# A change to a kernel

A Trainium2 kernel in raw Bass. Each change is traced through the code before it is run; then its result is given, and at the end why.

## The inputs

From the reference program:

~~~python
kernel_name = 'mk_decoder_preln_d1_seqx_r8_d9ac2f'
~~~

The reference program's inputs, by name, type and shape:

~~~text
x: float32 [1, 1024, 128]
ctx_768: float32 [1, 6404, 96]
L0_attn_Wqvk: float32 [128, 384]
L0_attn_Wo: float32 [128, 128]
L0_xattn_Wq: float32 [128, 128]
L0_xattn_bq: float32 [128]
L0_xattn_Wk: float32 [96, 128]
L0_xattn_bk: float32 [128]
L0_xattn_Wv: float32 [96, 128]
L0_xattn_bv: float32 [128]
L0_xattn_Wo: float32 [128, 128]
L0_xattn_bo: float32 [128]
L0_ffn_router_w: float32 [128, 8]
L0_ffn_router_b: float32 [8]
L0_ffn_W1: float32 [8, 128, 512]
L0_ffn_b1: float32 [8, 512]
L0_ffn_W2: float32 [8, 512, 128]
L0_ffn_b2: float32 [8, 128]
~~~

## The kernel

This version passes the check below. Parts that the changes do not touch are left out, as marked.

~~~python
# ... lines 1 to 3 stand in the diff
F32 = mybir.dt.float32
F32R = mybir.dt.float32r
BF16 = mybir.dt.bfloat16
I32 = mybir.dt.int32
U32 = mybir.dt.uint32
ACT = mybir.ActivationFunctionType
ALU = mybir.AluOpType
AX = mybir.AxisListType
SEQ, D = 1024, 128
H = 16
HD = D // H
KV, C = 6404, 96
P = 128
NBLK = SEQ // P
HALF = 512
NHALF = SEQ // HALF
KT = KV // P
TAIL = KV - KT * P
QUADS, LANES = 4, 4
ROWS = 32
COPIES = 4
PARTS = 2
Q_SIGNS = (-1.0, 1.0, -1.0, 1.0)
K_SIGNS = (-1.0, -1.0, 1.0, 1.0)
VC = HD + 1
E, FF = 8, 512
# ... lines 30 to 35 stand in the diff
SLACK = 1.02
FINITE = 1e30
CLAMP = 10000.0
SIDE_BANK = 6
OUT_BANK = 7
SLOTS = 15
FFN_RING = 4
LAG = 2
CHUNK = 4
KRING = 3
CT_RING = 4
NCHUNK = -(-KV // (CHUNK * P))
PIECES = ((0, 13), (13, 26), (26, 38), (38, 50))
PIECE = 13 * P
PIECE_RING = 5
# ... lines 51 to 64 left out
def self_plan():
    banks, batches = [], []
    for half in range(NHALF):
        for two in range(0, QUADS, 2):
            base = len(banks)
            full = [[(two + g, t, half, q0, n, col) for g, t, q0, n, col in bank] for bank in SELF_BANKS[half]]
            banks += [(r, pieces) for pieces in full for r in range(LANES)]
            for g, order in enumerate(SELF_SUMS[half]):
                for i, (n, piece) in enumerate(order):
# ... lines 74 to 129 stand in the diff
FIRST_HALF = unit_ends(0)[QUADS - 1][3] + BATCH_LAG[0] + 1
def piece_of(t):
    return next(n for n, (a, b) in enumerate(PIECES) if a <= t < b)
# ... lines 133 to 137 left out
TAIL_AT = (10, 37)
NORMS_AT, COLUMNS_AT = 42, 45
CLEAR_AT = 52
# ... lines 141 to 148 stand in the diff
        def sb(name, shape, dt=F32):
            return stack.enter_context(nc.sbuf_tensor(name, shape, dt))
        def sem(name):
            return stack.enter_context(nc.semaphore(name))
        x_sb = sb("x_sb", [P, NBLK, D])
        xn = sb("xn", [P, NBLK, D])
        xnT = sb("xnT", [P, SEQ])
        attnT = sb("attnT", [P, SEQ])
        heads = sb("heads", [P, SEQ // 32, QUADS, HD])
# ... lines 158 to 167 stand in the diff
        ktail_quads = sb("ktail_quads", [P, QUADS * (P + LANES * TAIL)], F32R)
        v_ctx = sb("v_ctx", [P, H, KT + 1, VC])
        v_self = sb("v_self", [P, H, NBLK, VC])
        v_gen = sb("v_gen", [P, KT + 1, VC])
        k_ring = sb("k_ring", [P, PIECE_RING * PIECE], F32R)
# ... lines 173 to 176 left out
        probs = sb("probs", [P, SLOTS, HALF])
        gate_rows = probs[:, FFN_RING:FFN_RING + 2, :]
        hidden = probs[:, 0:FFN_RING, :]
        ptail = sb("ptail", [P, SEQ])
# ... lines 181 to 184 left out
        wq_sb = sb("wq_sb", [D, D])
# ... lines 186 to 190 left out
        bq_quads = sb("bq_quads", [P, QUADS])
        bo_rows = sb("bo_rows", [P, D])
        rw_sb = sb("rw_sb", [D, E])
        rb_sb = sb("rb_sb", [E, 1])
        b1_rows = sb("b1_rows", [E * NF, P])
        b1_sb = sb("b1_sb", [P, E * NF])
# ... lines 197 to 203 stand in the diff
        row_no = sb("row_no", [P, 1], I32)
        row_bit = sb("row_bit", [P, 2], I32)
        low = sb("low", [P, 2])
        q_sign = sb("q_sign", [P, 1])
        spread = v_self[:, :, :, :].rearrange("p h t c -> p (h t c)")[0:PARTS * E, 0:E * P]
# ... lines 209 to 251 left out
        psum = stack.enter_context(nc.psum_tensor("psum", [P, 8, HALF], F32))
        def bank(b):
            return psum[:, b, :]
        ks_dram = nc.dram_tensor("ks_parts", (H * ROWS, SEQ), F32).ap()
        qs_dram = nc.dram_tensor("qs_parts", (H * ROWS, SEQ), F32).ap()
        kc_dram = nc.dram_tensor("kc_parts", (PARTS, D, KV), F32).ap()
        qc_dram = nc.dram_tensor("qc_parts", (H * ROWS, SEQ), F32).ap()
        heads_dram = nc.dram_tensor("heads_gen", (H, SEQ, HD), F32).ap()
        s = {}
# ... lines 261 to 269 stand in the diff
            "pool_step spread_made kctx_stored0 kctx_stored1 kctx_stored2 ktail_made "
            "k_loaded0 k_loaded1 k_loaded2 k_loaded3 k_loaded4"
        ).split():
            s[name] = sem(name)
# ... lines 274 to 284 stand in the diff
        tiles_of = (NBLK, KT)
        def choose(eng, ph, fast, general):
            eng.wait_ge(s["bounded_made"], ph + 1)
            within = eng.value_load(bounded[0:1, ph:ph + 1], min_val=0, max_val=1)
            eng.cond(within, fast, general)
# ... lines 290 to 293 left out
        def _(sp):
# ... lines 295 to 306 left out
            sp.dma_start(ctail[:, :], ctx[0, KT * P:KV, :]).then_inc(s["ctail_loaded"], 16)
# ... lines 308 to 328 left out
            for n in range(KRING):
                sp.wait_ge(s[f"kctx_stored{n}"], 16 * len(range(n, NCHUNK, KRING)))
            def load_piece(load):
                g, n = load // len(PIECES) % QUADS, load % len(PIECES)
                a, b = PIECES[n]
                slot = load % PIECE_RING
                for r in range(LANES):
                    h = LANES * g + r
                    for j in range(COPIES):
                        row = ROWS * r + HD * j
                        sp.dma_start(k_ring[row:row + HD, slot * PIECE:slot * PIECE + (b - a) * P].bitcast(F32),
# ... lines 340 to 345 stand in the diff
                sp.sem_inc(G[ph]["stored"], 16)
                with sp.Fori(0, H) as h:
                    sp.wait_ge(G[ph]["round"], h * NBLK + 1)
                    if ph == 0:
                        sp.dma_start(k_gen[0].bitcast(F32), k_dram[bass.ds(h * ROWS, ROWS), :]).then_inc(G[0]["kq"], 16)
                    else:
                        for j in range(COPIES):
                            sp.dma_start(k_gen[1][HD * j:HD * j + HD, :].bitcast(F32),
                                         k_dram[j // 2, bass.ds(h * HD, HD), :]).then_inc(G[1]["kq"], 16)
# ... lines 355 to 369 left out
            def self_scored():
                sp.wait_ge(L[0]["qk_done"], n_groups(0))
            def load_general_self():
                sp.wait_ge(s["qkquad_split"], 4 * QUADS)
                store_parts(0, ks_dram, k_self)
                store_parts(0, qs_dram, q_all[:, :, :])
                sp.wait_ge(G[0]["parts"], 32)
                general_head_loop(0, ks_dram, qs_dram)
# ... lines 378 to 396 stand in the diff
                sp.wait_ge(G[1]["parts"], 16)
                general_head_loop(1, kc_dram, qc_dram)
            choose(sp, 1, lambda: sp.nop(), load_general_cross)
            out_v = out[0].rearrange("(b p) d -> p b d", p=P)
            for hf in range(NHALF):
                sp.wait_ge(s["out_done"], hf + 1)
                sp.dma_start(out_v[:, 4 * hf:4 * hf + 4, :], result[:, 4 * hf:4 * hf + 4, :]).then_inc(s["out_stored"], 16)
            sp.wait_ge(s["out_stored"], 16 * NHALF)
        @block.gpsimd
        def _(pool):
            made = {}
            def after(ins, what="pool_step"):
                made[what] = made.get(what, 0) + 1
                ins.then_inc(s[what], 1)
                pool.wait_ge(s[what], made[what])
            after(pool.memset(ident[:, :], 0.0))
            after(pool.affine_select(out=ident[:, :], in_=ident[:, :], compare_op=ALU.not_equal, fill=1.0, base=0,
                               pattern=[[-1, P]], channel_multiplier=1), "ident_made")
            after(pool.iota(row_no[:, :], pattern=[[0, 1]], base=0, channel_multiplier=1), "rows_made")
            after(pool.memset(w1_region[C:C + 1, 0:CT_RING * CHUNK * P], 1.0), "ones_made")
            after(pool.memset(ctailT[C:C + 1, :, :], 1.0), "ones_made")
# ... lines 418 to 426 stand in the diff
                                         pattern=[[-width, n]], channel_multiplier=1))
                after(pool.affine_select(out=t[:, :], in_=t[:, :], compare_op=ALU.is_ge, fill=0.0, base=width - 1,
                                   pattern=[[width, n]], channel_multiplier=-1), "consts_made")
            after(pool.memset(share[:, :], 1.0 / KV), "consts_made")
            after(pool.memset(ktail_quads[:, :].bitcast(F32), 0.0), "consts_made")
            for e in range(E):
                after(pool.memset(expert_no[:, :, e], float(e)), "consts_made")
            v_all = (v_self, v_ctx)
            n_v = (NBLK, KT + 1)
            def nothing_to_load():
                pool.nop()
            def load_v_general(ph):
                if ph == 0:
                    pool.memset(mask_wide, 0.0).then_inc(G[0]["tail"], 1)
                    pool.wait_ge(G[0]["tail"], 1)
                    pool.affine_select(out=mask_wide, in_=mask_wide, compare_op=ALU.is_ge, fill=MASKED, base=SEQ - P,
                                       pattern=[[-1, 2 * SEQ - P]], channel_multiplier=1).then_inc(G[0]["mask"], 1)
                    pool.wait_ge(G[0]["mask"], 1)
                with pool.Fori(0, H) as h:
                    pool.wait_ge(G[ph]["round"], h * NBLK + 1)
                    pool.tensor_copy(v_gen[:, 0:n_v[ph], :],
                                     v_all[ph][:, bass.ds(h, 1), :, :].rearrange("p a t c -> p (a t) c"))\
                        .then_inc(G[ph]["v"], 1)
# ... lines 450 to 456 stand in the diff
                after(pool.affine_select(out=spread, in_=spread, compare_op=ALU.not_equal, fill=1.0,
                                         base=-E * part, pattern=[[-1, E], [0, P]], channel_multiplier=1))
            pool.wait_ge(s["vctx_done"], NCHUNK)
            pool.wait_ge(s["tail_done"], 1)
# ... lines 461 to 467 stand in the diff
                act.activation(dst, src, ACT.Copy).then_inc(done, n)
            def norm_transposed(hf, sem, n):
                act.wait_ge(s["normT_ps"], n)
                evac(xnT[:, hf * HALF:(hf + 1) * HALF], bank(hf), s[sem])
            def quad_weights(which, w, signs, done):
                for j in range(COPIES):
                    act.activation(w_quads[:, which, :, :, j, :], w.rearrange("p (g r d) -> p g r d", g=QUADS, r=LANES),
                                   ACT.Copy, scale=signs[j]).then_inc(done, 1)
# ... lines 476 to 478 left out
            def self_squares(n):
                act.wait_ge(s["qkself_ps"], n + 1)
                here = slice(n // 2 * HALF, (n // 2 + 1) * HALF)
                act.activation((sq_q, sq_k)[n % 2][:, here], bank(QK_BANKS[n]), ACT.Square).then_inc(s["sq_self"], 1)
# ... lines 483 to 502 left out
            for hf in range(NHALF):
# ... lines 504 to 506 left out
                act.wait_ge(s["vself_ps"], hf + 1)
                evac(v_self[:, :, 4 * hf:4 * hf + 4, 0:HD].rearrange("p h t d -> p t h d"),
                     bank(6 + hf).rearrange("p (t h d) -> p t h d", t=4, h=H), s["vself_done"])
            for m in range(4 * QUADS):
                act.wait_ge(s["qkquad_ps"], m + 1)
                if m >= 2:
                    act.wait_ge(s["qkquad_split"], m - 1)
                evac(high[:, m % 2, :].bitcast(F32R), bank(QK_BANKS[m % 4]), s["qkquad_high"])
            ctx_transposed(2)
            for c in range(1, NCHUNK):
                ctx_keys(c)
# ... lines 518 to 528 stand in the diff
                                   scale=SC[ph]).then_inc(L[ph]["exp_done"], 1)
                    for hf in range(NHALF):
# ... lines 531 to 537 stand in the diff
                nc_, keys = chunks_of[ph], keys_of[ph]
                with act.Fori(0, H) as h:
                    with act.Fori(0, NBLK) as b:
# ... lines 541 to 556 left out
            for n in range(KRING):
                act.wait_ge(s[f"kctx_stored{n}"], 16 * len(range(n, NCHUNK, KRING)))
# ... lines 559 to 591 left out
        def _(dve):
            made = {}
            def step(ins, what="dve_step"):
                made[what] = made.get(what, 0) + 1
                ins.then_inc(s[what], 1)
                dve.wait_ge(s[what], made[what])
# ... lines 598 to 675 left out
            dve.wait_ge(s["consts_made"], N_CONSTS)
            dve.wait_ge(s["vctx_ps"], NCHUNK)
# ... lines 678 to 680 left out
            dve.tensor_copy(v_ctx[0:H * TAIL, :, KT, HD], tail_rows[:, :]).then_inc(s["tail_done"], 1)
# ... lines 682 to 691 left out
            def residual(base, hf, src):
                dve.wait_ge(s["proj_ps"], base + hf + 1)
# ... lines 694 to 696 left out
            def rows_turned(hf):
                dve.wait_ge(s["normT_ps"], 2 + hf + 1)
                dve.tensor_copy(xnT[:, hf * HALF:(hf + 1) * HALF], bank(SIDE_BANK)).then_inc(s["normT_done"], 1)
            def query_squares(hf):
                dve.wait_ge(s["qcross_ps"], hf + 1)
                step(dve.tensor_scalar(x_plain, bank(SIDE_BANK), bq_sb[:, 0:1], None, ALU.add), "qquad_step")
                step(dve.tensor_tensor(sq_x[:, hf * HALF:(hf + 1) * HALF], x_plain, x_plain, ALU.mult), "sq_cross")
            def query_parts(m):
                g, hf = m % QUADS, m // QUADS
                dve.wait_ge(s["qquad_ps"], m + 1)
                dve.tensor_scalar(x_high.bitcast(F32R), bank(SIDE_BANK), bq_quads[:, g:g + 1], None, ALU.add)
                step(dve.tensor_scalar(x_low, bank(SIDE_BANK), bq_quads[:, g:g + 1], low[:, 0:1], ALU.add, ALU.mult),
                     "qquad_step")
# ... lines 710 to 716 stand in the diff
                def unit(n):
                    g, hf, batches, _ = ends[n]
                    dve.wait_ge(L[ph]["pv_batches"], batches)
                    dve.transpose(turned[:, hf, :], bank(OUT_BANK)).then_inc(L[ph][f"turned{hf}"], 1)
                    kept[hf] += 1
                    dve.wait_ge(L[ph][f"turned{hf}"], kept[hf])
                    got = turned[:, hf, :].rearrange("p (c v) -> p c v", v=32)
                    dve.reciprocal(rden[:, hf, :], got[:, :, HD]).then_inc(L[ph][f"rden{hf}"], 1)
                    dve.wait_ge(L[ph][f"rden{hf}"], kept[hf])
                    nb = HALF // 32
                    dve.tensor_tensor(heads[:, hf * nb:(hf + 1) * nb, g, :], got[:, :, 0:HD],
                                      rden[:, hf, :].unsqueeze(2).to_broadcast([P, nb, HD]),
                                      ALU.mult).then_inc(L[ph]["kept"], 1)
# ... lines 730 to 744 stand in the diff
                        if group in beside:
                            beside[group]()
                while n < len(ends):
                    unit(n)
# ... lines 749 to 755 stand in the diff
                    ins.then_inc(G[ph]["dve"], 1)
                    dve.wait_ge(G[ph]["dve"], n * per_round + steps_in_round[0])
# ... lines 758 to 765 left out
                with dve.Fori(0, H) as h:
                    with dve.Fori(0, NBLK) as b:
# ... lines 768 to 771 left out
                        for c in range(nc_):
# ... lines 773 to 775 left out
                            if ph == 0:
                                at = b * -P + ((NBLK - 1) * P + c * HALF)
                                ins = dve.scalar_tensor_tensor(raw(c, w), src, scale, mask_wide[:, bass.ds(at, w)],
# ... lines 779 to 783 left out
                        if ph == 1:
                            for c in range(nc_):
                                w = min(HALF, keys - c * HALF)
                                ins = dve.tensor_tensor(turned[:, 0, 0:w], raw(c, w), raw(c, w), ALU.not_equal)
# ... lines 788 to 850 left out
            before = dict(made)
# ... lines 852 to 858 left out
            choose(dve, 0, lambda: normalise(0, first_half), general_self)
            heads_turned(1)
            dve.wait_ge(s["ktail_loaded"], 16 * LANES * COPIES)
            dve.tensor_tensor(ktail_quads[:, :].rearrange("p (g x) -> p g x", g=QUADS)[:, :, 0:LANES * TAIL]
                              .rearrange("p g (r t) -> p g r t", r=LANES),
# ... lines 864 to 869 stand in the diff
            normalise_rows(1)
            rows_turned(1)
# ... lines 872 to 894 left out
            dve.tensor_tensor(gap[:, :], top[:, :, 1], top[:, :, 0], ALU.subtract).then_inc(s["gap_done"], 1)
# ... lines 896 to 923 left out
        def _(pe):
            def transpose_norm(hf, n, dst):
                pe.wait_ge(s["norm_done"], n)
                for b in range(4 * hf, 4 * hf + 4):
                    mm = pe.transpose(bank(dst)[:, b % 4 * P:(b % 4 + 1) * P], xn[:, b, :], ident[:, :])
# ... lines 929 to 956 left out
            def transpose_ctx(c):
                if c >= 4:
                    pe.wait_ge(s["ctxT_done"], c - 1)
                for t in range(c * CHUNK, min((c + 1) * CHUNK, KT)):
# ... lines 961 to 963 left out
                    mm = pe.transpose(bank(ctxT_bank(c))[0:C, t % CHUNK * P:(t % CHUNK + 1) * P], ctx_sb[:, t, :], ident[:, :])
                if c == NCHUNK - 1:
                    pe.wait_ge(s["ctail_loaded"], 16)
                    at = KT * P - c * CHUNK * P
                    mm = pe.transpose(bank(ctxT_bank(c))[0:C, at:at + TAIL], ctail[:, :], ident[0:TAIL, 0:TAIL])
                mm.then_inc(s["ctxT_ps"], 1)
            def project_ctx(c):
# ... lines 971 to 977 left out
                for t in range(c * CHUNK, min((c + 1) * CHUNK, KT)):
                    at = t % CHUNK * P
                    mm = pe.matmul(bank(4 + c % 2)[:, t % CHUNK * D:(t % CHUNK + 1) * D], ctxT[:, c % CT_RING, at:at + P],
                                   wv_sb[:, :], start=True, stop=True)
                if c == NCHUNK - 1:
                    pe.wait_ge(s["ctailT_done"], 1)
                    mm = pe.matmul(bank(4 + c % 2)[0:H * TAIL, 2 * D:3 * D], ctailT[:, :, :].rearrange("c h t -> c (h t)"),
                                   wv_sb[:, :], start=True, stop=True)
                mm.then_inc(s["vctx_ps"], 1)
# ... lines 987 to 1000 left out
            pe.wait_ge(s["wself_quads"], 2 * COPIES)
            self_quads()
            pe.wait_ge(s["qkquad_split"], 4 * QUADS)
            transpose_ctx(2)
            for c in range(1, NCHUNK):
# ... lines 1006 to 1008 left out
                if c == 1:
                    pe.wait_ge(s["consts_made"], N_CONSTS)
                    pe.wait_ge(s["sq_self"], 4)
                    pe.wait_ge(s["vself_done"], 2)
                    for n, src in enumerate((sq_q, sq_k)):
                        for b in range(NBLK):
                            mm = norms(src, b * P, bank(6), (n * NBLK + b) * H)
                    mm.then_inc(s["norms_self"], 1)
# ... lines 1017 to 1019 left out
            pe.wait_ge(s["sq_ctx"], NCHUNK)
            pe.wait_ge(s["bounded_made"], 1)
# ... lines 1022 to 1031 stand in the diff
                        if ph == 0:
                            keys = k_self[rows, g, t * P:(t + 1) * P]
# ... lines 1034 to 1052 stand in the diff
                        elif ph == 1:
                            pe.wait_ge(s["attnT_done"], 2)
                        turned_of[hf] += 1
# ... lines 1056 to 1076 stand in the diff
                    done = group - BATCH_LAG[ph]
                    if ph == 0 and done in MASKED_GROUPS:
                        pe.wait_ge(L[0]["masked"], masks_through(done))
# ... lines 1080 to 1085 stand in the diff
                        beside[group]()
                if n < len(batches):
                    pe.wait_ge(L[0]["masked"], len(MASKED_GROUPS))
                while n < len(batches):
                    sum_batch(n)
                    n += 1
            def general(ph):
                nc_, keys, n_tiles = chunks_of[ph], keys_of[ph], tiles_of[ph]
                pe.sem_inc(G[ph]["round"], 1)
                with pe.Fori(0, H) as h:
                    with pe.Fori(0, NBLK) as b:
                        n = h * NBLK + b
                        pe.wait_ge(G[ph]["kq"], (h + 1) * (16, 16 * COPIES)[ph])
# ... lines 1099 to 1108 left out
                        def turn(c):
# ... lines 1110 to 1114 left out
                            for t in range(4 * c, min(4 * c + 4, n_tiles)):
                                mm = pe.transpose(bank(2 + c % 2)[:, t % 4 * P:(t % 4 + 1) * P],
                                                  raw(c)[:, t % 4 * P:(t % 4 + 1) * P], ident[:, :])
                            if ph == 1 and c == nc_ - 1:
                                at = n_tiles % 4 * P
                                mm = pe.transpose(bank(2 + c % 2)[0:H * TAIL, at:at + P],
# ... lines 1121 to 1124 left out
                        for c in range(nc_):
                            pe.wait_ge(G[ph]["turned"], n * nc_ + c + 1)
                            for t in range(4 * c, min(4 * c + 4, n_tiles)):
                                last = ph == 0 and t == n_tiles - 1
                                mm = pe.matmul(bank(6)[:, 0:VC], turned[:, c % 2, t % 4 * P:(t % 4 + 1) * P],
                                               v_gen[:, t, :], start=(t == 0), stop=last)
                            if ph == 1 and c == nc_ - 1:
                                at = n_tiles % 4 * P
                                mm = pe.matmul(bank(6)[:, 0:VC], turned[0:H * TAIL, c % 2, at:at + P],
# ... lines 1134 to 1286 left out
def kernel(**inputs):
# ... lines 1288 to 1292 left out
    for name in _NAMES:
        a = np.ascontiguousarray(inputs[name])
        arrays[f"in_{name}"] = a
        args.append(nc.dram_tensor(f"in_{name}", a.shape, mybir.dt.from_np(a.dtype), kind="ExternalInput").ap())
# ... lines 1297 to 1300 left out
~~~

## The check

Each version is built for the chip and then run in the instruction-level simulator with its race detector on. The run must end, and the outputs must be finite and agree with the reference within bounds. A version can fail by a data race, a semaphore race, a deadlock, NaN or inf, wrong values, a read of memory that it has not written, or a refusal by the build. The simulator fills memory that was never written with NaN and refuses most reads of bytes that still belong to an earlier tile.

## Change 1, to the kernel above

~~~diff
--- before.py
+++ after.py
@@ -1,3 +1,4 @@
+import math
 from contextlib import ExitStack
 import concourse.bass as bass
 from concourse import mybir
@@ -30,6 +31,11 @@
 NF = FF // P
 SELF_SCALE = float(D) ** -0.5
 CROSS_SCALE = float(HD) ** -0.5
+LN2 = math.log(2.0)
+QUERY_SCALE = CROSS_SCALE / LN2
+ROUND = 1.5 * 2.0 ** 23
+LEAD = -0.0013276471992752258
+POWERS = (-753.2122192382812, 522.0867309570312, -180.93753051757812, 41.80864715576172, -7.287735462188721)
 EPS = 1e-5
 MASKED = -1e30
 BOUND = 60.0
@@ -74,56 +80,123 @@
                     batches.append((two + g, half, i == 0, i == len(order) - 1,
                                     [(base + n * LANES + r, full[n][piece]) for r in range(LANES)]))
     return banks, batches
+VECTOR_TILES = (2, 14, 26, 38)
+VECTOR_LAG = 10
 def cross_plan():
-    banks, batches = [], []
-    for half in range(NHALF):
-        for g in range(QUADS):
-            for t in range(KT):
-                at = len(banks)
-                piece = (g, t, half, 0, HALF, 0)
-                banks += [(r, [piece]) for r in range(LANES)]
-                batches.append((g, half, t == 0, False, [(at + r, piece) for r in range(LANES)]))
-            batches.append((g, half, False, True, None))
-    return banks, batches
-def score_groups(runs, slot):
+    units = [(half, g) for half in range(NHALF) for g in range(QUADS)]
+    return [(half, g, [(t, n > 0 and t in VECTOR_TILES) for t in range(KT)]) for n, (half, g) in enumerate(units)]
+def score_groups(banks, sizes, slot):
     groups, at = [], 0
-    for left, sizes in runs:
-        n = 0
-        while left:
-            w = min(sizes[n % 2], left)
-            slot = slot if slot + w <= SLOTS else 0
-            groups.append((at, w, n % 2 * sizes[0], slot))
-            slot, at, left, n = slot + w, at + w, left - w, n + 1
+    while at < len(banks):
+        w = min(sizes[len(groups) % 2], len(banks) - at)
+        slot = slot if slot + w <= SLOTS else 0
+        groups.append((banks[at:at + w], len(groups) % 2 * sizes[0], slot, False))
+        slot, at = slot + w, at + w
     return groups, slot
-PLANS = (self_plan(), cross_plan())
-SELF_GROUPS, NEXT_SLOT = score_groups(((len(PLANS[0][0]), (3, 3)),), 0)
-BESIDE = 198
-CROSS_GROUPS, _ = score_groups(((BESIDE, (3, 3)), (len(PLANS[1][0]) - BESIDE, (4, 3))), NEXT_SLOT)
+def cross_groups(slot):
+    groups, batches = [], []
+    waiting, n = [], 0
+    half_full = []
+    pending = []
+    group_of = {}
+    def emit(sizes, flush=False):
+        nonlocal slot, n
+        while half_full:
+            w = sizes[n % 2]
+            mine = 1 if waiting else 0
+            if len(half_full) < w - mine and not flush:
+                return
+            act = [half_full.pop(0) for _ in range(min(w - mine, len(half_full)))]
+            slot = slot if slot + len(act) <= SLOTS else 0
+            for bank in act:
+                group_of[bank] = len(groups)
+            here = list(act)
+            if mine:
+                group_of[waiting[0]] = len(groups)
+                here.append(waiting.pop(0))
+            groups.append((here, n % 2 * sizes[0], slot, bool(mine)))
+            slot, n = slot + len(act), n + 1
+    for unit, (half, g, tiles) in enumerate(cross_plan()):
+        for t, vector in tiles:
+            sizes = (3, 3) if unit == 0 else (4, 3)
+            if unit == 1 and t == 0:
+                emit((3, 3), True)
+                n = 0
+            (waiting if vector else half_full).extend((r, g, t, half) for r in range(LANES))
+            emit(sizes)
+    emit((4, 3), True)
+    for unit, (half, g, tiles) in enumerate(cross_plan()):
+        order = []
+        for t, vector in tiles:
+            ready = max(group_of[r, g, t, half] for r in range(LANES))
+            order.append((ready + (VECTOR_LAG if vector else 0), t, vector))
+        last = max(ready for ready, t, vector in order if not vector)
+        order = sorted((min(ready, last), vector, t) for ready, t, vector in order)
+        for i, (ready, vector, t) in enumerate(order):
+            batches.append((g, half, i == 0, False, t, ready, vector))
+        batches.append((g, half, False, True, None, last, False))
+    return groups, batches, group_of
+SELF_BANK_LIST, SELF_BATCHES = self_plan()
+SELF_GROUPS, NEXT_SLOT = score_groups(SELF_BANK_LIST, (3, 3), 0)
+CROSS_GROUPS, CROSS_BATCHES, CROSS_GROUP_OF = cross_groups(NEXT_SLOT)
 GROUPS = (SELF_GROUPS, CROSS_GROUPS)
-GROUP_OF = [[n for n, (_, w, _, _) in enumerate(groups) for _ in range(w)] for groups in GROUPS]
+SELF_AT = [(n, i) for n, (here, _, _, _) in enumerate(SELF_GROUPS) for i in range(len(here))]
+VECTOR_WORK = [(unit, g, half, t, [CROSS_GROUP_OF[r, g, t, half] for r in range(LANES)])
+               for unit, (half, g, tiles) in enumerate(cross_plan()) for t, vector in tiles if vector]
 BATCH_LAG = (1, 0)
 def n_groups(ph):
     return len(GROUPS[ph])
-def place(ph, at):
-    first, _, psum, slot = GROUPS[ph][GROUP_OF[ph][at]]
-    return psum + at - first, slot + at - first
+def scalar_banks(ph, group):
+    here, _, _, vector = GROUPS[ph][group]
+    return len(here) - vector
+def slot_of(bank):
+    group = CROSS_GROUP_OF[bank]
+    here, _, slot, _ = CROSS_GROUPS[group]
+    return slot + here.index(bank)
+def meets(ph, a, b, which):
+    size = (lambda n: len(GROUPS[ph][n][0])) if which == 1 else (lambda n: scalar_banks(ph, n))
+    return GROUPS[ph][a][which] < GROUPS[ph][b][which] + size(b) and GROUPS[ph][b][which] < GROUPS[ph][a][which] + size(a)
 def before_in(ph, group, which):
-    _, w, *at = GROUPS[ph][group]
-    at = at[which - 2]
-    return next((n for n in range(group - 1, -1, -1)
-                 if GROUPS[ph][n][which] < at + w and at < GROUPS[ph][n][which] + GROUPS[ph][n][1]), None)
+    return next((n for n in range(group - 1, -1, -1) if meets(ph, n, group, which)), None)
+def taken_before(group):
+    return sum(CROSS_GROUPS[n][3] for n in range(1 + max([m for m in range(group) if meets(1, m, group, 1)], default=-1)))
 def batch_ready(ph, n):
-    places = PLANS[ph][1][n][4] or PLANS[ph][1][n - 1][4]
-    return GROUP_OF[ph][max(at for at, _ in places)]
+    if ph == 1:
+        return CROSS_BATCHES[n][5]
+    return max(SELF_AT[at][0] for at, _ in SELF_BATCHES[n][4])
+def batch_groups(ph, n):
+    if ph == 1:
+        g, half, _, _, t, _, vector = CROSS_BATCHES[n]
+        return [] if t is None or vector else [CROSS_GROUP_OF[r, g, t, half] for r in range(LANES)]
+    return [SELF_AT[at][0] for at, _ in SELF_BATCHES[n][4]]
+BATCHES = (SELF_BATCHES, CROSS_BATCHES)
+THROUGH = []
+for _ph in range(2):
+    _last = [0] * len(GROUPS[_ph])
+    for _n in range(len(BATCHES[_ph])):
+        for _group in batch_groups(_ph, _n):
+            _last[_group] = max(_last[_group], _n + 1)
+    for _group in range(1, len(_last)):
+        _last[_group] = max(_last[_group], _last[_group - 1])
+    THROUGH.append(_last)
 def batches_through(ph, group):
-    return 1 + max(n for n, b in enumerate(PLANS[ph][1])
-                   if b[4] and any(GROUP_OF[ph][at] <= group for at, _ in b[4]))
+    return THROUGH[ph][group]
+def vector_batch(unit, t):
+    half, g, _ = cross_plan()[unit]
+    return 1 + next(n for n, b in enumerate(CROSS_BATCHES) if b[0] == g and b[1] == half and b[4] == t)
 def unit_ends(ph):
-    return [(g, half, n + 1, batch_ready(ph, n)) for n, (g, half, _, last, _) in enumerate(PLANS[ph][1]) if last]
+    return [(b[0], b[1], n + 1, batch_ready(ph, n)) for n, b in enumerate(BATCHES[ph]) if b[3]]
 def diagonals(group):
-    first, w, _, _ = GROUPS[0][group]
-    return [(place(0, at)[1], col) for at in range(first, first + w) for _, t, half, q0, n, col in PLANS[0][0][at][1]
-            if half * HALF + q0 == t * P]
+    here, _, slot, _ = GROUPS[0][group]
+    blocks = sorted((col, slot + i) for i, (_, pieces) in enumerate(here)
+                    for _, t, half, q0, n, col in pieces if half * HALF + q0 == t * P)
+    runs = []
+    for col, at in blocks:
+        if runs and runs[-1][2] == col and sum(runs[-1][:2]) == at:
+            runs[-1][1] += 1
+        else:
+            runs.append([at, 1, col])
+    return runs
 MASKED_GROUPS = [g for g in range(n_groups(0)) if diagonals(g)]
 def masks_through(group):
     return sum(g <= group for g in MASKED_GROUPS)
@@ -141,8 +214,9 @@
 def load_of(half, g, t):
     return (half * QUADS + g) * len(PIECES) + piece_of(t)
 def piece_scored(load):
-    last = max(i for i, (_, ((g, t, half, *_),)) in enumerate(PLANS[1][0]) if load_of(half, g, t) == load)
-    return GROUP_OF[1][last] + 1
+    half, g = load // len(PIECES) // QUADS, load // len(PIECES) % QUADS
+    a, b = PIECES[load % len(PIECES)]
+    return 1 + max(CROSS_GROUP_OF[r, g, t, half] for t in range(a, b) for r in range(LANES))
 def decoder_layer(nc, x, ctx, wqvk, wo_s, wq, bq, wk, bk, wv, bv, wo_x, bo, rw, rb, w1, b1, w2, b2, out):
     stack = ExitStack()
     with stack:
@@ -158,10 +232,15 @@
         ctx_region = sb("ctx_region", [P, KT * C])
         ctx_sb = ctx_region[:, :].rearrange("p (t c) -> p t c", c=C)
         w2_sb = ctx_region[:, 0:E * NF * D].rearrange("p (e f d) -> p e f d", e=E, f=NF)
+        vector_p = ctx_region[:, 0:LANES * HALF].rearrange("p (r c) -> p r c", r=LANES)
+        vector_v = ctx_region[:, LANES * HALF:LANES * HALF + H * len(VECTOR_TILES) * VC]\
+            .rearrange("p (h t c) -> p h t c", h=H, t=len(VECTOR_TILES))
         ctail = sb("ctail", [TAIL, C])
         w1_region = sb("w1_region", [P, E * FF])
         ctxT = w1_region[0:C + 1, 0:CT_RING * CHUNK * P].rearrange("p (r c) -> p r c", r=CT_RING)
         w1_sb = w1_region[:, :].rearrange("p (e f) -> p e f", e=E)
+        vector_n = w1_region[:, 0:LANES * HALF].rearrange("p (r c) -> p r c", r=LANES)
+        vector_u = w1_region[:, LANES * HALF:2 * LANES * HALF].rearrange("p (r c) -> p r c", r=LANES)
         ctailT = sb("ctailT", [C + 1, H, TAIL])
         kparts_bc = sb("kparts_bc", [P, 2, PARTS, CHUNK * P])
         ktail = sb("ktail", [P, QUADS, TAIL])
@@ -197,7 +276,6 @@
         b2_sb = sb("b2_sb", [E, D])
         b2T_sb = sb("b2T_sb", [D, E])
         ident = sb("ident", [P, P])
-        causal = sb("causal", [P, P])
         head_rows = sb("head_rows", [P, H], BF16)
         tail_rows = sb("tail_rows", [H * TAIL, H])
         lane_rows = sb("lane_rows", [P, LANES])
@@ -261,9 +339,9 @@
         for name in (
             "x_loaded0 x_loaded1 wself_loaded ctx_loaded0 ctx_loaded1 ctx_loaded2 ctx_loaded3 wctx_loaded ctail_loaded wlate_loaded wffn_loaded "
             "ident_made rows_made consts_made outs_cleared ones_made low_made bq_made dve_step wself_quads wcross_quads "
-            "norm_done normT_ps normT_done xT_done qkself_ps qkquad_ps qkquad_high qkquad_split vself_ps vself_done "
+            "norm_done normT_ps normT_done qkself_ps qkquad_ps qkquad_high qkquad_split vself_ps vself_done "
             "ctxT_ps ctxT_done ctailT_done kctx_ps kctx_first kctx_split vctx_ps vctx_done tail_done ktail_loaded "
-            "attnT_done proj_ps resid_done qcross_ps qquad_ps qquad_step qquad_split tail_ps tail_exp "
+            "attnT_done proj_ps qcross_ps qquad_ps qquad_step qquad_split tail_ps tail_exp "
             "b_ps b_done cb_done router_ps logitsT_done logits_ps y_scaled gap_done gap_exp_done combine_done combineT_ps combineT_done "
             "cb_ps hid_ps hid_relu hid_used yT_done y_ps out_done out_stored "
             "sq_self norms_self sq_ctx norms_ctx sq_cross norms_cross cols_done colsT_ps bounded_made "
@@ -274,11 +352,11 @@
         L = []
         for phase in ("self", "cross"):
             L.append({n: sem(f"{phase}_{n}") for n in (
-                "qk_done exp_done masked pv_batches turned0 turned1 rden0 rden1 kept").split()})
+                "qk_done exp_done pv_batches turned0 turned1 rden0 rden1 kept " + ("masked" if phase == "self" else "rounded taken power made")).split()})
         G = [{n: sem(f"general{ph}_{n}") for n in (
             "parts kq q v mask round scored copied maxed exped tail turned_ps turned pv dve attn "
             "uniform nan_ps stored heads step").split()} for ph in range(2)]
-        SC = [SELF_SCALE, CROSS_SCALE]
+        SC = [SELF_SCALE, LN2]
         LATE = 7 + 2 * LANES + QUADS * LANES
         keys_of = (SEQ, KV)
         chunks_of = [-(-n // HALF) for n in keys_of]
@@ -340,6 +418,12 @@
                                      kc_dram[j // 2, h * HD:(h + 1) * HD, a * P:b * P]).then_inc(s[f"k_loaded{slot}"], 16)
             for load in range(K_SELF_PIECE):
                 load_piece(load)
+            for r in range(LANES):
+                for j in range(COPIES):
+                    row = ROWS * r + HD * j
+                    sp.dma_start(ktail[row:row + HD, :, :],
+                                 kc_dram[j // 2].rearrange("(g r d) c -> r d g c", g=QUADS, r=LANES)[r, :, :, KT * P:KV])\
+                        .then_inc(s["ktail_loaded"], 16)
             def store_parts(ph, dram, sbuf):
                 sp.dma_start(dram.rearrange("(g p) c -> p g c", p=P), sbuf.bitcast(F32)).then_inc(G[ph]["parts"], 16)
             def general_head_loop(ph, k_dram, q_dram):
@@ -378,19 +462,12 @@
             choose(sp, 0, self_scored, load_general_self)
             for load in range(K_SELF_PIECE, PIECE_RING):
                 load_piece(load)
-            for r in range(LANES):
-                for j in range(COPIES):
-                    row = ROWS * r + HD * j
-                    sp.dma_start(ktail[row:row + HD, :, :],
-                                 kc_dram[j // 2].rearrange("(g r d) c -> r d g c", g=QUADS, r=LANES)[r, :, :, KT * P:KV])\
-                        .then_inc(s["ktail_loaded"], 16)
-            sp.wait_ge(s["tail_done"], 1)
-            sp.wait_ge(s["vctx_done"], NCHUNK)
-            sp.dma_start(w1_sb, w1.rearrange("e d f -> d e f")).then_inc(s["wffn_loaded"], 16)
-            sp.dma_start(w2_sb, w2.rearrange("e (f p) d -> p e f d", p=P)).then_inc(s["wffn_loaded"], 16)
             for load in range(PIECE_RING, LOADS):
                 sp.wait_ge(L[1]["qk_done"], piece_scored(load - PIECE_RING))
                 load_piece(load)
+            sp.wait_ge(L[1]["pv_batches"], vector_batch(*VECTOR_WORK[-1][0::3][:2]))
+            sp.dma_start(w1_sb, w1.rearrange("e d f -> d e f")).then_inc(s["wffn_loaded"], 16)
+            sp.dma_start(w2_sb, w2.rearrange("e (f p) d -> p e f d", p=P)).then_inc(s["wffn_loaded"], 16)
             def load_general_cross():
                 sp.wait_ge(L[1]["qk_done"], n_groups(1))
                 store_parts(1, qc_dram, q_all[:, :, :])
@@ -418,9 +495,6 @@
             after(pool.memset(v_self[:, :, :, HD], 1.0), "ones_made")
             after(pool.memset(v_ctx[:, :, 0:KT, HD], 1.0), "ones_made")
             after(pool.memset(v_ctx[:, :, KT, :], 0.0), "ones_made")
-            after(pool.memset(causal[:, :], 1.0))
-            after(pool.affine_select(out=causal[:, :], in_=causal[:, :], compare_op=ALU.is_ge, fill=0.0, base=0,
-                               pattern=[[1, P]], channel_multiplier=-1), "consts_made")
             for t, width, n in ((head_rows, HD, H), (tail_rows, TAIL, H), (lane_rows, ROWS, LANES)):
                 after(pool.memset(t[:, :], 1.0))
                 after(pool.affine_select(out=t[:, :], in_=t[:, :], compare_op=ALU.is_ge, fill=0.0, base=0,
@@ -450,7 +524,15 @@
                 pool.wait_ge(G[ph]["round"], H * NBLK + 1)
                 pool.wait_ge(G[ph]["v"], H)
             pool.wait_ge(s["vself_done"], 2)
-            choose(pool, 0, nothing_to_load, lambda: load_v_general(0))
+            def mask_weights():
+                for group in MASKED_GROUPS:
+                    pool.wait_ge(L[0]["exp_done"], group + 1)
+                    for at, n, col in diagonals(group):
+                        here = probs[:, at:at + n, col:col + P]
+                        ins = pool.affine_select(out=here, in_=here, compare_op=ALU.is_ge, fill=0.0, base=0,
+                                                 pattern=[[0, n], [1, P]], channel_multiplier=-1)
+                    ins.then_inc(L[0]["masked"], 1)
+            choose(pool, 0, mask_weights, lambda: load_v_general(0))
             pool.wait_ge(s["proj_ps"], 2)
             after(pool.memset(spread, 0.0))
             for part in range(PARTS):
@@ -461,7 +543,7 @@
             choose(pool, 1, nothing_to_load, lambda: load_v_general(1))
             pool.wait_ge(s["proj_ps"], 3)
             after(pool.tensor_copy(spread_parts, spread), "spread_made")
-        N_CONSTS = 1 + 3 + 2 + E
+        N_CONSTS = 3 + 2 + E
         @block.scalar
         def _(act):
             def evac(dst, src, done, n=1):
@@ -518,11 +600,12 @@
                 if c + 2 < NCHUNK:
                     ctx_transposed(c + 2)
             act.wait_ge(s["wlate_loaded"], 16 * LATE)
-            quad_weights(2, wq_sb[:, :], Q_SIGNS, s["wcross_quads"])
+            quad_weights(2, wq_sb[:, :], [sign * QUERY_SCALE for sign in Q_SIGNS], s["wcross_quads"])
             def exponentials(ph):
-                for g, (first, w, at, slot) in enumerate(GROUPS[ph]):
+                for g, (_, at, slot, _) in enumerate(GROUPS[ph]):
+                    w = scalar_banks(ph, g)
                     act.wait_ge(L[ph]["qk_done"], g + 1)
-                    held = before_in(ph, g, 3)
+                    held = before_in(ph, g, 2)
                     if held is not None:
                         act.wait_ge(L[ph]["pv_batches"], batches_through(ph, held))
                     act.activation(probs[:, slot:slot + w, :], psum[:, at:at + w, :], ACT.Exp,
@@ -531,7 +614,7 @@
                         if ph == 1 and g == TAIL_AT[hf] + 3:
                             act.wait_ge(s["tail_ps"], hf + 1)
                             act.activation(ptail[:, hf * HALF:(hf + 1) * HALF], bank(SIDE_BANK), ACT.Exp,
-                                           scale=CROSS_SCALE).then_inc(s["tail_exp"], 1)
+                                           scale=LN2).then_inc(s["tail_exp"], 1)
                 if ph == 0:
                     act.wait_ge(L[0]["pv_batches"], batches_through(0, n_groups(0) - 3))
             def general_exponentials(ph):
@@ -710,7 +793,7 @@
                 step(dve.tensor_tensor(q_all[:, g, hf * HALF:(hf + 1) * HALF], x_low, x_high, ALU.subtract), "qquad_split")
             def signed_biases():
                 dve.wait_ge(s["wlate_loaded"], 16 * LATE)
-                step(dve.tensor_scalar(bq_quads[:, :], bq_quads[:, :], q_sign[:, 0:1], None, ALU.mult), "bq_made")
+                step(dve.tensor_scalar(bq_quads[:, :], bq_quads[:, :], q_sign[:, 0:1], QUERY_SCALE, ALU.mult, ALU.mult), "bq_made")
             def normalise(ph, beside=None):
                 ends = unit_ends(ph)
                 kept = [0, 0]
@@ -730,15 +813,41 @@
                     dve.wait_ge(L[ph]["kept"], n + 1)
                     if g == QUADS - 1 and (ph, hf) != (0, 1):
                         heads_turned(hf)
+                def vector_tile(n):
+                    unit_no, g, half, t, groups = VECTOR_WORK[n]
+                    if n:
+                        dve.wait_ge(L[1]["made"], n)
+                    for r in range(LANES):
+                        scores = bank(GROUPS[1][groups[r]][1] + scalar_banks(1, groups[r]))
+                        dve.wait_ge(L[1]["qk_done"], groups[r] + 1)
+                        dve.tensor_scalar(vector_n[:, r, :], scores, ROUND, None, ALU.add).then_inc(L[1]["rounded"], 1)
+                        dve.wait_ge(L[1]["rounded"], n * LANES + r + 1)
+                        dve.scalar_tensor_tensor(vector_u[:, r, :], vector_n[:, r, :], ROUND, scores,
+                                                 ALU.subtract, ALU.subtract).then_inc(L[1]["taken"], 1)
+                    power = [n * (len(POWERS))]
+                    def powered(ins):
+                        power[0] += 1
+                        ins.then_inc(L[1]["power"], 1)
+                        dve.wait_ge(L[1]["power"], power[0])
+                    dve.wait_ge(L[1]["taken"], (n + 1) * LANES)
+                    powered(dve.tensor_scalar(vector_n.bitcast(I32), vector_n, 127.0 - ROUND, 2.0 ** 23, ALU.add, ALU.mult))
+                    if n:
+                        before, _, _, t_before, _ = VECTOR_WORK[n - 1]
+                        dve.wait_ge(L[1]["pv_batches"], vector_batch(before, t_before))
+                    powered(dve.scalar_tensor_tensor(vector_p, vector_u, POWERS[4], vector_u, ALU.add, ALU.mult))
+                    for c in (3, 2, 1):
+                        powered(dve.scalar_tensor_tensor(vector_p, vector_p, POWERS[c], vector_u, ALU.add, ALU.mult))
+                    dve.scalar_tensor_tensor(vector_p, vector_p, POWERS[0], vector_n, ALU.add, ALU.mult)\
+                        .then_inc(L[1]["made"], 1)
                 n = 0
+                if ph == 1:
+                    for tile, (unit_no, _, _, _, _) in enumerate(VECTOR_WORK):
+                        while n < unit_no:
+                            unit(n)
+                            n += 1
+                        vector_tile(tile)
                 if ph == 0:
                     for group in range(n_groups(0)):
-                        if group in MASKED_GROUPS:
-                            dve.wait_ge(L[0]["exp_done"], group + 1)
-                            for at, col in diagonals(group):
-                                here = probs[:, at, col:col + P]
-                                ins = dve.tensor_tensor(here, here, causal[:, :], ALU.mult)
-                            ins.then_inc(L[0]["masked"], 1)
                         while n < len(ends) and ends[n][3] + 1 <= group:
                             unit(n)
                             n += 1
@@ -749,7 +858,7 @@
                     n += 1
             def general_rows(ph):
                 nc_, keys = chunks_of[ph], keys_of[ph]
-                scale = (SELF_SCALE, CROSS_SCALE)[ph]
+                scale = (SELF_SCALE, LN2)[ph]
                 steps_in_round = [0]
                 def then(ins, n, per_round):
                     steps_in_round[0] += 1
@@ -864,6 +973,9 @@
                               ktail[:, :, :].unsqueeze(2).to_broadcast([P, QUADS, LANES, TAIL]),
                               lane_rows[:, :].unsqueeze(1).unsqueeze(3).to_broadcast([P, QUADS, LANES, TAIL]),
                               ALU.mult).then_inc(s["ktail_made"], 1)
+            for n, t in enumerate(VECTOR_TILES):
+                ins = dve.tensor_scalar(vector_v[:, :, n, :], v_ctx[:, :, t, :], LEAD, None, ALU.mult)
+            step(ins)
             for m in range(1, QUADS):
                 query_parts(m)
             residual(0, 1, SIDE_BANK)
@@ -1022,10 +1134,14 @@
             for t in range(KT + 1):
                 mm = norms(sq_ctx, t * P if t < KT else KV - P, bank(6 + t // 32), t % 32 * H)
             mm.then_inc(s["norms_ctx"], 1)
+            loads_met = set()
             def score_group(ph, group):
-                first, w, psum_at, _ = GROUPS[ph][group]
-                for n in range(w):
-                    r, pieces = PLANS[ph][0][first + n]
+                here, psum_at, _, _ = GROUPS[ph][group]
+                for n, (r, *pieces) in enumerate(here):
+                    if ph == 0:
+                        pieces = pieces[0]
+                    else:
+                        pieces = [(*pieces, 0, HALF, 0)]
                     rows = slice(ROWS * r, ROWS * r + ROWS)
                     into = bank(psum_at + n)
                     for g, t, hf, q0, n_q, col in pieces:
@@ -1034,19 +1150,18 @@
                         else:
                             load = load_of(hf, g, t)
                             slot, t0 = load % PIECE_RING, PIECES[piece_of(t)][0]
-                            if r == 0 and t == t0:
+                            if load not in loads_met:
+                                loads_met.add(load)
                                 pe.wait_ge(s[f"k_loaded{slot}"], 16 * LANES * COPIES * (load // PIECE_RING + 1))
                             keys = k_ring[rows, slot * PIECE + (t - t0) * P:slot * PIECE + (t - t0 + 1) * P]
                         mm = pe.matmul(into[:, col:col + n_q], keys,
                                        q_all[rows, g, hf * HALF + q0:hf * HALF + q0 + n_q], start=True, stop=True)
                 mm.then_inc(L[ph]["qk_done"], 1)
             def attention(ph, beside):
-                batches = PLANS[ph][1]
-                v_all = (v_self, v_ctx)[ph]
-                units = [0]
+                batches = BATCHES[ph]
                 turned_of = [0, 0]
                 def sum_batch(n):
-                    g, hf, first, last, places = batches[n]
+                    g, hf, first, last = batches[n][:4]
                     if first:
                         if n:
                             pe.wait_ge(L[ph][f"turned{batches[n - 1][1]}"], turned_of[batches[n - 1][1]])
@@ -1056,21 +1171,33 @@
                     for r in range(LANES):
                         h = LANES * g + r
                         into = bank(OUT_BANK)[ROWS * r:ROWS * r + VC, :]
-                        if places is None:
-                            mm = pe.matmul(into, v_all[:, h, KT, :], ptail[:, hf * HALF:(hf + 1) * HALF],
+                        if ph == 0:
+                            at, (_, t, _, q0, w, col) = batches[n][4][r]
+                            group, i = SELF_AT[at]
+                            mm = pe.matmul(into[:, q0:q0 + w], v_self[:, h, t, :],
+                                           probs[:, GROUPS[0][group][2] + i, col:col + w], start=first, stop=last)
+                            continue
+                        t, vector = batches[n][4], batches[n][6]
+                        if t is None:
+                            mm = pe.matmul(into, v_ctx[:, h, KT, :], ptail[:, hf * HALF:(hf + 1) * HALF],
                                            start=False, stop=last)
-                            continue
-                        at, (_, t, _, q0, w, col) = places[r]
-                        mm = pe.matmul(into[:, q0:q0 + w], v_all[:, h, t, :],
-                                       probs[:, place(ph, at)[1], col:col + w], start=first, stop=last)
+                        elif vector:
+                            mm = pe.matmul(into, vector_v[:, h, VECTOR_TILES.index(t), :], vector_p[:, r, :],
+                                           start=first, stop=last)
+                        else:
+                            mm = pe.matmul(into, v_ctx[:, h, t, :], probs[:, slot_of((r, g, t, hf)), :],
+                                           start=first, stop=last)
                     mm.then_inc(L[ph]["pv_batches"], 1)
                 n = 0
+                vector_sums = 0
                 for group in range(n_groups(ph)):
                     pe.wait_ge(L[ph]["exp_done"], group + 1)
                     if group + 2 < n_groups(ph):
-                        held = before_in(ph, group + 2, 2)
+                        held = before_in(ph, group + 2, 1)
                         if held > group:
                             pe.wait_ge(L[ph]["exp_done"], held + 1)
+                        if ph == 1 and taken_before(group + 2):
+                            pe.wait_ge(L[1]["taken"], taken_before(group + 2))
                         score_group(ph, group + 2)
                     elif ph == 0:
                         score_group(1, group + 2 - n_groups(0))
@@ -1080,6 +1207,9 @@
                     while n < len(batches) and batch_ready(ph, n) <= done:
                         if batches[n][4] is None:
                             pe.wait_ge(s["tail_exp"], batches[n][1] + 1)
+                        if ph == 1 and batches[n][6]:
+                            vector_sums += 1
+                            pe.wait_ge(L[1]["made"], vector_sums)
                         sum_batch(n)
                         n += 1
                     if group in beside:
~~~

### Trace

1. Hunks in order.
   - Constants LN2, QUERY_SCALE, ROUND, LEAD and POWERS appear.
   - The planner is rewritten: cross groups become (banks, psum, slot, vector flag), and tiles 2, 14, 26, 38 of units 1 to 7 go to the Vector engine.
   - `piece_scored` is restated.
   - `vector_p` and `vector_v` alias `ctx_region`; `vector_n` and `vector_u` alias `w1_region`.
   - `causal`, `xT_done` and `resid_done` go. Cross gains `rounded taken power made` and loses `masked`.
   - The ktail DMAs move earlier and the w1/w2 DMAs later.
   - Pool takes over the masking, and N_CONSTS drops by one.
   - Scales become LN2. DVE gets `vector_tile` and writes `vector_v`. PE gets `loads_met`, `taken` and `made` waits.

2. Arithmetic. n = y + 1.5·2^23, so `vector_n` holds ROUND + k, and u = (n − ROUND) − y = k − y. The result must be 2^k·2^(−u). The chain gives u^5 + P4u^4 + P3u^3 + P2u^2 + P1u + P0, which is scaled by LEAD in `vector_v`. LEAD·P0 = 1.0000, LEAD·P1 = −0.6931, LEAD·P2 = 0.2402. These are the series of 2^(−u). The scale also covers column HD of `vector_v`, so the denominator agrees.

3. Exponent bits. 127 − ROUND = −12582785 is below 2^24 in size, so it is exact. (k+127)·2^23 with k up to about 87 stays below 2^31, and k near −87 stays positive. The int32 write lands in place on the same elements. Count of `power`: 1 + 1 + 3 = 5 = len(POWERS), so the base n·5 is right.

4. Scales. `wcross_quads` weights and `bq_quads` both carry QUERY_SCALE, and ACT, the tail and the general rows use LN2. QUERY_SCALE·LN2 = CROSS_SCALE. `query_squares` uses `bq_sb`, a different buffer. No mismatch.

5. Operands. `scalar_tensor_tensor(vector_u, vector_n, ROUND, scores, ...)` has one PSUM input, and the Trainium skill's PSUM page allows one. Outputs are 4-byte in SBUF. `pool.affine_select` touches only `probs` in SBUF. All legal.

6. Space and extents. `ctx_region` has 50·96 = 4800 columns; `vector_v` ends at 2048 + 16·4·9 = 2624. `w1_region` has 4096, exactly two 2048 blocks. SBUF shrinks by `causal`.

7. Are the aliased regions free? DVE passes `dve.wait_ge(s["vctx_ps"], NCHUNK)` before writing `vector_v`. PE's last ctx transposes and ctxT matmuls precede that increment. The ones column was made by Pool before `consts_made`, which DVE also awaits. The w1/w2 load now waits for `vector_batch(*VECTOR_WORK[-1][0::3][:2])`; `[0::3]` of (unit, g, half, t, groups) is (unit, t), correct. That batch follows the last `made`, so all four buffers are dead.

8. Cross groups. Unit 0 has 200 banks in threes: 66 full groups plus a flushed pair in group 66 (banks 0–1). n resets, so group 67 takes banks 0–3. At iteration 65 PE scores group 67; held = 66 > 65, so it waits for `exp_done` 67. Group 66 was scored at iteration 64, so no cycle. Bank 6 is first used by group 68, later than in the old plan, after the beside work at 10, 37, 42 and 45.

9. A middle unit has 184 scalar banks and 16 vector banks. A vector group holds w − 1 scalar banks and the vector bank last. ACT reads `psum[at:at+w]` with w = `scalar_banks`; DVE reads bank at + `scalar_banks`. Banks are disjoint. After tile 38, 11 scalar tiles (44 banks) remain, enough to drain four waiting banks; no key is missing in `group_of`.

10. Can PE overwrite an unread vector score? `taken_before(group+2)` counts vector groups through the latest overlapping one. `waiting` is FIFO with r ascending, the order of `VECTOR_WORK`, so the k-th bank matches `taken` = k. Closed by `pe.wait_ge(L[1]["taken"], ...)`.

11. Cycle through DVE? Before unit u's tiles, DVE runs `unit(u-1)`, needing the last batch of u−1, summed at iteration last(u−1). By then PE has scored last+2, requiring `taken` for groups up to about last. At most 3 scalar banks are left over before unit u; adding tile 0 emits them before tile 2 enters `waiting`. So unit u's vector banks lie beyond last, and nothing is circular.

12. `vector_p` reuse: tile n waits for vector batch n−1, which PE issues after `made` = n. Batch n has lag 10, and tiles are about 19 groups apart. `vector_n` and `vector_u` are rewritten only after `made` n. First batch of a unit is scalar tile 0, so `start=first` clears bank 7 properly; the ptail batch keeps `last`.

13. Probs ring. ACT waits on the nearest overlapping group, with `THROUGH` a running maximum. Held is about four groups back and its batches are ready within one or two groups, before iteration g.

14. K ring. `loads_met` waits at the first bank that meets a load, scalar or vector. `piece_scored` takes the maximum over all tiles including delayed ones, so a reload cannot overtake a vector score. The moved ktail DMAs still follow the `kctx_stored` waits.

15. Masking. Value col − partition ≥ 0 is kept, the old causal triangle. Runs merge only equal columns and adjacent slots. Does one increment cover several selects? Each Q7 core takes instructions in order, and completion needs all eight, so the last implies the earlier. PE waits for `masked` before the batches. DVE's removed `exp_done` waits only guarded the masks; printed unit and beside reads have their own waits.

16. N_CONSTS: 3 + share + ktail_quads + E = 3 + 2 + 8, matching Pool's increments.

17. The general branches: SP's new `pv_batches` wait stands before its branch, and the lines that would raise it in the general cross case are left out. `loads_met` drops waits in a later-traced branch. Both matter only if a bound fails.

18. Weighing: no fault was found on the fast path. The riskiest new access is DVE reading a score bank that PE later refills; the `taken` wait closes it. Residual risk lies in unseen lines, the general branch and Pool's unwaited selects. The forecast is a pass.

Verdict before the run: it passes the check (chance of passing: 77 in 100).

### Result

The version passed the check. It also gave the right result on a Trainium2 chip.

## Why change 1 passed

A near version failed with a data race:

~~~text
RaceCondition: Single-core race (core 0)
READ(k_ring) without proper synchronization with prior op WRITE(k_ring) that updates k_loaded2 to 272, but this READ only waited on k_loaded2 >= 256. The prior op is SDMA packets on HWDGE queue of SP (qSPDynamicHW) engines 0,1,2,3,4,5,6,7 (#184 on engine 0).
Prior Instruction I-343 :  SP DMACopy wait:S[cross_qk_done]>=51 out=[dt.float32@k_ring_set+3328:[[8320, 8], [1, 1536]]] in=[dt.float32@kc_parts_set+209792:[[6404, 8], [1, 1536]]] queue=qSPDynamicHW mode=Copy oob_is_err=True cce_op=AluOpType.bypass single_packet=False ant_dge_precooked=True  update:S[k_loaded2]+=16
[cut]
~~~

From that version to this one:

~~~diff
--- before.py
+++ after.py
@@ -1135,4 +1135,5 @@
                 mm = norms(sq_ctx, t * P if t < KT else KV - P, bank(6 + t // 32), t % 32 * H)
             mm.then_inc(s["norms_ctx"], 1)
+            loads_met = set()
             def score_group(ph, group):
                 here, psum_at, _, _ = GROUPS[ph][group]
@@ -1150,5 +1151,6 @@
                             load = load_of(hf, g, t)
                             slot, t0 = load % PIECE_RING, PIECES[piece_of(t)][0]
-                            if r == 0 and t == t0:
+                            if load not in loads_met:
+                                loads_met.add(load)
                                 pe.wait_ge(s[f"k_loaded{slot}"], 16 * LANES * COPIES * (load // PIECE_RING + 1))
                             keys = k_ring[rows, slot * PIECE + (t - t0) * P:slot * PIECE + (t - t0 + 1) * P]
~~~

The easiest break is in `k_ring`. `PIECES` starts loads at tiles 0, 13, 26 and 38, and 26 and 38 are also in `VECTOR_TILES`, whose banks queue in `waiting` and are placed last in their group. The near version waited only `if r == 0 and t == t0`, so the wait sat on a bank that can be scored after later tiles of the same load.

In unit 1, 152 banks precede tile 38. Groups of 4 and 3 take 151 of them and leave (3, tile 37). The next group takes 3 banks: (3, tile 37), (0, tile 39), then (0, tile 38). Tile 39 is therefore read before the wait. At tile 26, 102 of 104 banks are gone and two scalar banks of tile 25 fill the group, so that load is safe.

The message fits load 7. Its slot is 2, 3328 is 2·1664, 1536 is 12·128, source offset 209792 is 32·6404 + 38·128, and `cross_qk_done>=51` is `piece_scored(2)`. The read had only load 2's 256, while load 7 needs 512. The reading matmul is not named; it is likely that of (0, tile 39).

`if load not in loads_met:` waits at whichever bank first meets the load. The deciding rule, that a read must be ordered after the completion of the load that wrote its bytes, which the full count of that load shows, rests on the message and the Trainium skill's DMA page.

The trace in hindsight. The forecast was right. Step 14 decided it: it names the `loads_met` wait at the first bank, "scalar or vector", and the maximum in `piece_scored`. It did not work out that tile 39 precedes tile 38, and step 18 ranked the `taken` wait as the riskiest place instead.

Step 12 is false in "tiles are about 19 groups apart". Twelve tiles are 48 banks at 3.5 per group, about 14 groups; from tile 38 to the next unit's tile 2 it is 16. Both exceed the lag of 10, so its conclusion stands.

Step 17 rests on left-out lines; the result does not show that the general branches ran, so they stay open. The result settles the masking doubt of step 15 for the path that ran, on simulator and chip.

To carry over. When a planner reorders work so that some tiles are delayed, check that each load's wait stands at the first access in the new issue order, not at the tile with the lowest index. Check too that the slot's release covers the delayed tiles.
